# A change to a kernel

A Trainium2 kernel in raw Bass. Each change is traced through the code before it is run; then its result is given, and at the end why.

## The inputs

From the reference program:

~~~python
kernel_name = 'mk_seq_preln_d1_jaxref_r2_1cf509'
_drawn_inputs = setup_inputs
def setup_inputs(seed: int=0):
    np.random.seed(seed)
    _w = jnp.asarray
    def _L0_attn_setup():
        import jax, jax.numpy as jnp
        import numpy as np
        key = jax.random.key(seed)
        ks = jax.random.split(key, 5)
        B, S, D = (2, 1024, 512)
        scale = 0.02
        return {'x': jax.random.normal(ks[0], (B, S, D), dtype=jnp.float32), 'q_proj_weight': jax.random.normal(ks[1], (D, D), dtype=jnp.float32) * scale, 'k_proj_weight': jax.random.normal(ks[2], (D, D), dtype=jnp.float32) * scale, 'v_proj_weight': jax.random.normal(ks[3], (D, D), dtype=jnp.float32) * scale, 'o_proj_weight': jax.random.normal(ks[4], (D, D), dtype=jnp.float32) * scale}
    _L0_attn_in = _L0_attn_setup()
    def _L0_ffn_setup():
        import jax, jax.numpy as jnp
        import numpy as np
        FP8_MAX = 448.0
        def quant_fp8(x):
            amax = jnp.max(jnp.abs(x)).astype(jnp.float32)
            scale = jnp.minimum(FP8_MAX / jnp.maximum(amax, 1e-12), FP8_MAX)
            x_fp8 = jnp.clip(x * scale, -FP8_MAX, FP8_MAX).astype(jnp.float8_e4m3fn)
            return (x_fp8, 1.0 / scale)
        key = jax.random.key(seed)
        k1, k2, k3 = jax.random.split(key, 3)
        B, S, IN, OUT = (4, 4096, 512, 512)
        input = jax.random.normal(k1, (B, S, IN), dtype=jnp.float32)
        bound = 1.0 / np.sqrt(IN)
        weight = jax.random.uniform(k2, (OUT, IN), dtype=jnp.float32, minval=-bound, maxval=bound)
        bias = jax.random.uniform(k3, (OUT,), dtype=jnp.float32, minval=-bound, maxval=bound)
        return {'input': input, 'weight': weight, 'bias': bias}
    _L0_ffn_in = _L0_ffn_setup()
    _d = {'L0_attn_x': _L0_attn_in['x'], 'L0_attn_q_proj_weight': _L0_attn_in['q_proj_weight'], 'L0_attn_k_proj_weight': _L0_attn_in['k_proj_weight'], 'L0_attn_v_proj_weight': _L0_attn_in['v_proj_weight'], 'L0_attn_o_proj_weight': _L0_attn_in['o_proj_weight'], 'L0_ffn_weight': _L0_ffn_in['weight'], 'L0_ffn_bias': _L0_ffn_in['bias']}
    _x0 = _d['L0_attn_x']
    _d['L0_attn_x'] = jax.random.normal(jax.random.fold_in(jax.random.key(seed), 1), (8, 1024, 512), dtype=_x0.dtype)
    del _x0
    return _d
def setup_inputs(seed=0):
    import zlib
    import numpy as np
    out = dict(_drawn_inputs(seed))
    spreads = {}
    factors = {'L0_attn_q_proj_weight': 8.0,
     'L0_attn_k_proj_weight': 8.0,
     'L0_attn_v_proj_weight': 2.849,
     'L0_attn_o_proj_weight': 2.816,
     'L0_ffn_bias': 4.124}
    for name, (base, spread) in spreads.items():
        noise = np.random.default_rng([zlib.crc32(name.encode()), seed]).standard_normal(out[name].shape)
        drawn = base * np.exp(spread * noise) if base else spread * noise
        out[name] = jnp.asarray(drawn.astype(out[name].dtype))
    for name, factor in factors.items():
        out[name] = (out[name] * factor).astype(out[name].dtype)
    return out
~~~

## The kernel

This version passes the check below. Parts that the changes do not touch are left out, as marked.

~~~python
from contextlib import ExitStack
import concourse.bass as bass
from concourse import mybir
F32 = mybir.dt.float32
F32R = mybir.dt.float32r
BF16 = mybir.dt.bfloat16
U32 = mybir.dt.uint32
ALU = mybir.AluOpType
ACT = mybir.ActivationFunctionType
AX = mybir.AxisListType
B, S, D = 8, 1024, 512
HEADS = 16
HD = D // HEADS
P = 128
GH = P // HD
G = HEADS // GH
KC = D // P
QT = S // P
HALF = 512
TPH = HALF // P
TILES = B * QT
SCALE = HD ** -0.5
EPS = 1e-5
NEG = -3.0e38
MASKED = -1.0e30
KROWS = 3 * HD
STEPS = [(0, kt) for kt in range(TPH)] + [(1, kt) for kt in range(QT)]
NS = len(STEPS)
FIRST = (0, TPH)
LAST = (TPH - 1, NS - 1)
def first_column(s):
    qc, kt = STEPS[s]
    return max(0, kt - TPH * qc) * P
# ... lines 34 to 39 left out
MAX_UNITS = []
for half_of_q in range(2):
    for h in range(GH):
        for qt in range(half_of_q * TPH, (half_of_q + 1) * TPH):
            for kc in range(half_of_q + 1):
                last = kc == qt // TPH
# ... lines 46 to 115 stand in the diff
LAST_ITEMS, _ = counted(batch_order(False))
LAST_LN = {place: next(f for kind, g, i, f, *_ in items if (kind, i) == ("LB", QT - 1))
           for place, items in ((-1, FIRST_ITEMS), (G - 1, ITEMS))}
def build_kernel(nc, x, wq, wk, wv, wo, ffn_w, ffn_b, out):
    x_t = x.rearrange("b (t p) d -> (b t) p d", p=P)
# ... lines 121 to 126 stand in the diff
            return where.enter_context(nc.sbuf_tensor(name, shape, dt))
        def pb(where, name, shape, dt=F32):
            return where.enter_context(nc.psum_tensor(name, shape, dt))
        def sem(name):
            return ctx.enter_context(nc.semaphore(name))
        ident = sb(ctx, "ident", [P, P])
        ident_bf = sb(ctx, "ident_bf", [P, P], BF16)
# ... lines 134 to 140 stand in the diff
        w_rows = sb(mem, "w_rows", [P, 4, KC, D])
        w_high = sb(mem, "w_high", [P, 3, KC, D], F32R)
        w_low = sb(mem, "w_low", [P, 3, KC, D], F32R)
        bank = pb(mem, "w_bank", [P, 2, D])
# ... lines 145 to 149 left out
        with nc.Block() as block:
# ... lines 151 to 184 left out
            def _(act):
                for n, (w, c) in enumerate(units):
                    act.wait_ge(turned, n + 1)
                    to = w_high[:, w, c] if w < 3 else wo_T[:, c]
                    nc.scalar.activation(to, bank[:, n % 2], ACT.Copy).then_inc(high_out, 1)
            @block.vector
            def _(dve):
                for n, (w, c) in enumerate(units[:3 * KC]):
# ... lines 193 to 199 stand in the diff
        qk_part = sb(mem, "qk_part", [P, 2, 2, HALF], F32R)
        vT = sb(mem, "vT", [P, HALF])
        v_group = sb(mem, "v_group", [P, 2, QT, P])
        Qs = sb(mem, "Qs", [KROWS + 1, 2, GH, S], F32R)
        Ks = sb(mem, "Ks", [KROWS + 1, 2, GH, S], F32R)
# ... lines 205 to 226 stand in the diff
        fill_bank = pb(mem, "fill_bank", [P, 2, HALF])
        av_bank = pb(mem, "av_bank", [P, HALF])
        den_bank = pb(mem, "den_bank", [P, HALF])
        consts = sem("consts")
        ones_row = sem("ones_row")
        pool_passed, dve_passed, sp_passed = sem("pool_passed"), sem("dve_passed"), sem("sp_passed")
        scored = sem("scored")
        exp_done = sem("exp_done")
# ... lines 235 to 240 stand in the diff
        max_full = sem("max_full")
        max_free = sem("max_free")
        row_ready = sem("row_ready")
        fill_full = sem("fill_full")
        fill_free = [sem(f"fill_free{i}") for i in range(2)]
# ... lines 246 to 251 stand in the diff
        x_in_full = [sem(f"x_in_full{i}") for i in range(2)]
        bn_done = sem("bn_done")
        ln_stat_done = sem("ln_stat_done")
        eps_done = sem("eps_done")
        rstd_done = sem("rstd_done")
        x_norm_done = sem("x_norm_done")
        x_res_full = [sem(f"x_res_full{i}") for i in range(4)]
        x2_done = sem("x2_done")
# ... lines 260 to 266 stand in the diff
            return (BEFORE[0] + f) % 2, b * (PER_BATCH[0] // 2) + (BEFORE[0] + f) // 2
        def fill_count(b, f):
            return f + 1 if b is None else b * PER_BATCH[0] + (BEFORE[0] + f + 1)
        def high_count(b, h):
            return h + 1 if b is None else b * PER_BATCH[1] + (BEFORE[1] + h + 1)
        def bn_count(b, n):
            return n + 1 if b is None else b * PER_BATCH[2] + (BEFORE[2] + n + 1)
        def per_group(b, g, each, more):
            return (0 if b is None else b * (each * G)) + (each * g + more)
        def after(b, g):
# ... lines 277 to 282 stand in the diff
                body(b, ITEMS)
            body(B - 1, LAST_ITEMS)
        with nc.Block() as block:
            @block.gpsimd
            def _(pool):
# ... lines 288 to 291 left out
                nc.gpsimd.memset(mask[:], 0.0).then_inc(consts, 1)
                pool.wait_ge(consts, 1)
                nc.gpsimd.affine_select(out=mask[:], in_=mask[:], compare_op=ALU.is_ge, fill=MASKED, base=0,
                                        pattern=[[-1, P]], channel_multiplier=1).then_inc(consts, 1)
                nc.gpsimd.affine_select(out=mask_T[:], in_=mask_T[:], compare_op=ALU.is_ge, fill=MASKED, base=0,
# ... lines 297 to 313 stand in the diff
                            off = first_column(i)
                            pool.wait_ge(exp_done, per_group(b, g, GH * NS, GH * (i + 1) + 2))
                            pool.wait_ge(av_done, per_group(b, g, NS, FIRST[qc] + 1 + NS))
                            if ADDED.index(i) % (len(ADDED) // 2):
                                pool.wait_ge(added, per_group(b, g, len(ADDED), ADDED.index(i)))
                            for j in range(GH):
# ... lines 320 to 325 stand in the diff
                pe.wait_ge(consts, 3)
                pe.wait_ge(ones_row, 1)
                def fill_target(b, f):
                    bank, before = fill_no(b, f)
                    pe.wait_ge(fill_free[bank], before + 1)
                    return bank
# ... lines 332 to 351 stand in the diff
                            for t in range(TPH):
                                last = nc.tensor.transpose(fill_bank[:, bank, t * P:(t + 1) * P],
                                                           vT[:, t * P:(t + 1) * P], ident[:])
# ... lines 355 to 361 stand in the diff
                            if i == GH * TPH:
# ... lines 363 to 372 stand in the diff
                            nc.tensor.transpose(fill_bank[0:GH * QT, bank, 0:P], row_max[:],
                                                ident[:]).then_inc(fill_full, 1)
                        elif kind == "LB":
                            bank = fill_target(b, f)
                            pe.wait_ge(x_norm_done, next_batch_tiles(b, i) + 1)
                            for c in range(KC):
                                last = nc.tensor.transpose(fill_bank[:, bank, c * P:(c + 1) * P],
                                                           x_norm[:, i % 2, c * P:(c + 1) * P], ident[:])
# ... lines 381 to 387 stand in the diff
                            last.then_inc(fill_full, 1)
                        elif kind == "sc":
                            s, j = i
# ... lines 391 to 397 left out
                            last = nc.tensor.matmul(score_bank[:, j % 2, off:], Ks[:, g % 2, j, kt * P:(kt + 1) * P],
                                                    Qs[:, g % 2, j, q0 + off:q0 + HALF],
                                                    start=True, stop=not on_diagonal(s))
                            if on_diagonal(s):
                                last = nc.tensor.matmul(score_bank[:, j % 2, off:off + P], ident_bf[:], mask_T[:],
                                                        start=False, stop=True)
                            last.then_inc(scored, 1)
                        elif kind == "av":
                            qc, kt = STEPS[i]
                            off = first_column(i)
                            half_no = per_group(b, g, 2, qc)
                            if i in FIRST:
# ... lines 410 to 416 stand in the diff
                                last = nc.tensor.matmul(av_bank[rows, off:], v_group[:, g % 2, kt, rows],
                                                        tile[:, off:], start=i in FIRST, stop=i in LAST)
                            if i in DIRECT:
                                if i == LAST[1]:
                                    pe.wait_ge(added, per_group(b, g, len(ADDED), len(ADDED)))
                                    for j in range(GH):
                                        nc.tensor.matmul(den_bank[j * HD:(j + 1) * HD, :], ones[:], acc[:, 1, j],
                                                         start=False, stop=False)
                                for j in range(GH):
                                    last = nc.tensor.matmul(den_bank[j * HD:(j + 1) * HD, off:], ones[:],
# ... lines 427 to 435 stand in the diff
                                                        start=True, stop=True)
                            last.then_inc(den_done, 1)
                run(pe, work)
            @block.scalar
# ... lines 440 to 460 stand in the diff
                            gn = after(b, g)[1]
                            nc.scalar.activation(v_group[:, gn % 2, i * TPH:(i + 1) * TPH],
                                                 fill_bank[:, bank].rearrange("p (t c) -> p t c", t=TPH),
                                                 ACT.Copy).then_inc(v_done, 1)
                            act.wait_ge(v_done, per_group(*after(b, g), 2, i + 1))
                            act.sem_inc(fill_free[bank], 1)
# ... lines 467 to 471 left out
                        elif kind == "sc":
# ... lines 473 to 475 left out
                            if j == 0:
# ... lines 477 to 482 left out
                                else:
                                    k = RINGED.index(s)
                                    used = RINGED[k - 2] if k >= 2 else RINGED[k - 2] - NS
                                    act.wait_ge(av_done, per_group(b, g, NS, used + 1 + NS))
                                    if k >= 2 and used in ADDED:
                                        act.wait_ge(added, per_group(b, g, len(ADDED), ADDED.index(used) + 1))
                                    tile_of = probs[:, k % 2]
# ... lines 490 to 496 stand in the diff
                run(act, work)
# ... lines 498 to 505 stand in the diff
                nc.vector.memset(Ks[KROWS:KROWS + 1].bitcast(F32), 1.0).then_inc(ones_row, 1)
                dve.wait_ge(consts, 2)
                def low_part(b, item):
# ... lines 509 to 517 stand in the diff
                        cols = slice(i * P, (i + 1) * P)
                        nc.vector.tensor_tensor(xT[1][:, :, cols],
                                                fill_bank[:, bank].rearrange("p (c t) -> p c t", c=KC),
                                                xT[0][:, :, cols].bitcast(F32),
                                                ALU.subtract).then_inc(fill_free[bank], 1)
                    elif kind == "C":
                        dve.wait_ge(fill_full, fill_count(b, f))
# ... lines 525 to 587 stand in the diff
                            if i == 0:
                                dve.wait_ge(stats_saved, b + 1)
                            if i >= 2:
                                dve.wait_ge(x2_stat_done, b * QT + (i - 1))
                            dve.wait_ge(x_res_full[i % 4], b * 32 + 16 * (i // 4 + 1))
                            dve.wait_ge(fill_full, fill_count(b, f))
# ... lines 594 to 612 left out
            def _(sp):
                def load_x(b, i):
                    sp.sem_inc(sp_passed, 1)
                    sp.dma_start(x_in[:, i % 2], x_t[bass.ds(next_batch_tiles(b, i), 1)].rearrange(
                        "o p d -> p (o d)")).then_inc(x_in_full[i % 2], 16)
                for k in range(4):
                    sp.sem_inc(x2_stored[k], 1)
                def load_residual(b, i):
# ... lines 621 to 626 stand in the diff
                        load_x(b, 0)
                        load_x(b, 1)
# ... lines 629 to 649 stand in the diff
                        elif kind == "C":
                            gn = after(b, g)[1]
                            sp.wait_ge(fill_free[bank], before + 2)
                            for h in range(GH):
# ... lines 654 to 663 stand in the diff
                        elif kind == "sc" and g == G - 1 and i == (0, 0):
                            for k in range(4):
                                sp.wait_ge(x2_stored[k], b * 32 + 1)
                                sp.sem_inc(sp_passed, 1)
# ... lines 668 to 683 left out
def linear_block(nc, sb, pb, sem, x2_scratch, ffn_w, ffn_b, out_t, ident_bf, stats_all):
    UT = 2
    UNITS = TILES // UT
    SLOTS = 4
# ... lines 688 to 699 left out
        minus_half = sb(mem, "f_minus_half", [P, TILES])
        rstd = sb(mem, "f_rstd", [P, TILES])
        mul_col = sb(mem, "f_mul", [P, TILES])
        add_col = sb(mem, "f_add", [P, TILES])
        parts = sb(mem, "f_parts", [P, 4])
        amax = sb(mem, "f_amax", [P, 2])
        scale = sb(mem, "f_scale", [P, 2])
# ... lines 707 to 922 left out
def kernel(**inputs):
# ... lines 924 to 928 left out
    for name in _INS:
        a = _np.ascontiguousarray(inputs[name])
        arrays[f"in_{name}"] = a
        args.append(nc.dram_tensor(f"in_{name}", a.shape, mybir.dt.from_np(a.dtype), kind="ExternalInput").ap())
# ... lines 933 to 937 left out
~~~

## The check

Each version is built for the chip and then run in the instruction-level simulator with its race detector on. The run must end, and the outputs must be finite and agree with the reference within bounds. A version can fail by a data race, a semaphore race, a deadlock, NaN or inf, wrong values, a read of memory that it has not written, or a refusal by the build. The simulator fills memory that was never written with NaN and refuses most reads of bytes that still belong to an earlier tile. The race detector takes semaphore waits and drains, with what follows from them, as order. Queue order serves between TensorE's matmuls and transposes, except in the row-tile case below; on another engine it does not order a compute instruction's write after an earlier compute instruction's read, whatever the distance. It also counts as data races, when nothing orders them, two engines on one PSUM bank and 32-partition quadrant, reads included; two matmuls from different row tiles of one tiling mode into one bank and quadrant; and two Pool instructions in which different Q7 cores both read or both write the same 16 partitions, the cores being counted from each operand's start partition. A wait on an engine's compute instruction covers its earlier compute instructions. Most reads of SBUF or PSUM bytes last written under another tensor's name are refused, padding included.

## Change 1, to the kernel above

~~~diff
--- before.py
+++ after.py
@@ -46,70 +46,88 @@
                 MAX_UNITS.append((h, qt, kc, (qt - TPH * kc + 1) * P if last else HALF, last))
 NM = len(MAX_UNITS)
 PROJECTIONS = [(0, 0), (1, 0), (0, 1), (1, 1), (2, 0), (2, 1)]
-FILL = {0: "P0", 1: "P1", 2: "P2", 3: "P3 M4", 4: "M7", 5: "P4 M6", 6: "T0 M6", 7: "P5 M6",
-        8: "T1 M6", 9: "M7", 10: "M6", 11: "C0"}
-FILL_WITH_LN = {0: "P0", 1: "P1", 2: "P2", 3: "P3 M4", 4: "P4 M6", 5: "T0 P5 M5",
-                6: "LA0 LA1 T1 M6 LB0", 7: "LA2 M6 LB1", 8: "LA3 M3 LB2 LA4 M3 LB3",
-                9: "LA5 M7 LB4", 10: "LA6 M4 LB5 LA7 M4 LB6", 11: "C0 LB7"}
-def fill_items(text, done):
-    out = []
-    for word in text.split():
-        kind, n = word.rstrip("0123456789"), int(word.lstrip("PTMCLAB"))
-        if kind == "M":
-            out += [("M", done[0] + i) for i in range(n)]
-            done[0] += n
+PIECES = KC
+def spread(items, start, end):
+    return [(start + (end - start) * (n + 0.5) / len(items), item) for n, item in enumerate(items)]
+def projection(u):
+    return [("P", (u, piece)) for piece in range(PIECES)]
+def group_order(g, prepares, with_stats, with_ln):
+    placed = []
+    length = [HALF + 60 - first_column(s) for s in range(NS)]
+    at = [sum(length[:s]) / sum(length) for s in range(NS + 1)]
+    for s in range(NS):
+        for j, share in enumerate((0.0, 0.25, 0.55, 0.8)):
+            placed.append((at[s] + share * (at[s + 1] - at[s]), ("sc", g, (s, j))))
+        late = at[s] + 0.4 * (at[s + 1] - at[s])
+        if s > 0:
+            placed.append((late, ("av", g, s - 1)))
+        elif g > 0:
+            placed += [(late, ("av", g - 1, NS - 1)), (late + 1e-4, ("out", g - 1, 1)),
+                       (late + 2e-4, ("dout", g - 1, 1))]
+        if s - 1 == LAST[0]:
+            placed.append((late + 1e-4, ("out", g, 0)))
+    placed += [(at[6] + 1e-3, ("den", g, 0)), (at[6] + 1.1e-3, ("dout", g, 0))]
+    if g > 0:
+        placed += [(0.06, ("norm", g - 1, 0)), (0.14, ("norm", g - 1, 1))]
+    if g == G - 1:
+        placed.append((0.98, ("norm", g, 0)))
+    more = []
+    if with_stats:
+        more += spread([("LS", i) for i in range(QT)], 0.05, 0.90)
+    if prepares:
+        more += spread([x for u in range(4) for x in projection(u)], 0.0, Q_K_END)
+        if with_ln:
+            more.append((0.1, ("LR", 0)))
+            more += spread(projection(4), Q_K_END + 0.01, 0.36) + [(0.39, ("T", 0))]
+            more += spread(projection(5), 0.40, 0.45) + [(0.48, ("T", 1))]
+            for i in range(QT):
+                place = LN_START + LN_STEP * i
+                more += [(place, ("LA", i)), (place + 0.75 * LN_STEP, ("LB", i))]
         else:
-            out.append((kind, n))
-    return out
+            more += spread(projection(4), 0.42, 0.50) + [(0.55, ("T", 0))]
+            more += spread(projection(5), 0.60, 0.68) + [(0.73, ("T", 1))]
+        cost = [n + 70 for _, _, _, n, _ in MAX_UNITS]
+        for i in range(NM):
+            more.append((M_START + (M_END - M_START) * sum(cost[:i]) / sum(cost), ("M", i)))
+        more.append((M_END + 0.03, ("C", 0)))
+    placed += [(place, (kind, g, i)) for place, (kind, i) in more]
+    return [item for _, item in sorted(placed, key=lambda x: x[0])]
+Q_K_END = 0.30
+M_START, M_END = 0.36, 0.84
+LN_START, LN_STEP = 0.50, 0.06
 def batch_order(has_next):
     order = []
     for g in range(G):
-        prepares = has_next or g < G - 1
-        fill = (FILL_WITH_LN if g == G - 2 and has_next else FILL) if prepares else {}
-        done = [0]
-        for s in range(NS):
-            items = fill_items(fill.get(s, ""), done)
-            n = len(items)
-            part = [items[n * k // 4:n * (k + 1) // 4] for k in range(4)]
-            order += [("sc", g, (s, 0)), ("sc", g, (s, 1))]
-            order += [(k, g, i) for k, i in part[0]]
-            if s == 0 and g > 0:
-                order += [("av", g - 1, NS - 1), ("avev", g - 1, 1)]
-            if s > 0:
-                order += [("av", g, s - 1)]
-            if s - 1 == LAST[0]:
-                order += [("avev", g, 0)]
-            if s == 6:
-                order += [("den0", g, 0)]
-            order += [(k, g, i) for k, i in part[1]]
-            order += [("sc", g, (s, 2))]
-            order += [(k, g, i) for k, i in part[2]]
-            order += [("sc", g, (s, 3))]
-            order += [(k, g, i) for k, i in part[3]]
-            if s == 7:
-                order += [("norm", g, 0)]
-            if s == 1 and g > 0:
-                order += [("norm", g - 1, 1)]
-        assert not fill or done[0] == NM
-    order += [("av", G - 1, NS - 1), ("avev", G - 1, 1)]
-    order += [("O", G - 1, 0), ("O", G - 1, 1), ("norm", G - 1, 1)]
-    order += [("O", G - 1, tt) for tt in range(2, QT)] + [("stats", G - 1, 0)]
+        order += group_order(g, has_next or g < G - 1, has_next and g == G - 3, has_next and g == G - 2)
+    order += [("av", G - 1, NS - 1), ("out", G - 1, 1), ("dout", G - 1, 1)]
+    order += [("O", G - 1, 0), ("norm", G - 1, 1)]
+    order += [("O", G - 1, tt) for tt in range(1, QT)] + [("stats", G - 1, 0)]
     return order
 def first_order():
-    order = [("LA", -1, 0), ("LA", -1, 1)]
+    order = [("LS", -1, i) for i in range(QT)] + [("LR", -1, 0), ("LA", -1, 0)]
     for i in range(QT):
-        order += [("LB", -1, i)] + ([("LA", -1, i + 2)] if i + 2 < QT else [])
-    order += [("P", -1, i) for i in range(4)] + [("P", -1, 4), ("T", -1, 0), ("P", -1, 5), ("T", -1, 1)]
+        order += ([("LA", -1, i + 1)] if i + 1 < QT else []) + [("LB", -1, i)]
+    for u in range(6):
+        order += [(kind, -1, i) for kind, i in projection(u)]
+        if u >= 4:
+            order.append(("T", -1, u - 4))
     return order + [("M", -1, i) for i in range(NM)] + [("C", -1, 0)]
 F_KINDS = ("P", "T", "C", "LB", "O")
+def is_last_piece(kind, i):
+    return kind != "P" or i[1] == PIECES - 1
 def counted(order):
     f = high = bn = 0
     out = []
+    open_unit = False
     for kind, g, i in order:
+        assert not (open_unit and kind in F_KINDS and kind != "P")
         out.append((kind, g, i, f, high, bn))
-        f += kind in F_KINDS
-        high += kind == "LB" or (kind == "P" and i < 4)
-        bn += kind in ("LA", "O")
+        if kind == "P":
+            open_unit = not is_last_piece(kind, i)
+        if is_last_piece(kind, i):
+            f += kind in F_KINDS
+            high += kind == "LB" or (kind == "P" and i[0] < 4)
+            bn += kind in ("LS", "O")
     return out, (f, high, bn)
 FIRST_ITEMS, BEFORE = counted(first_order())
 ITEMS, PER_BATCH = counted(batch_order(True))
@@ -121,6 +139,7 @@
     out_t = out.rearrange("b (t p) d -> (b t) p d", p=P)
     w_scratch = nc.dram_tensor("w_scratch", (G, P, 6, KC, P), F32, kind="Internal").ap()
     x2_scratch = nc.dram_tensor("x2_scratch", (TILES, P, D), F32, kind="Internal").ap()
+    qk_scratch = nc.dram_tensor("qk_scratch", (4, 2, P, HALF), F32, kind="Internal").ap()
     ctx = ExitStack()
     with ctx:
         def sb(where, name, shape, dt=F32):
@@ -134,7 +153,7 @@
         wo_T = sb(ctx, "wo_T", [P, KC, D])
         stats_all = sb(ctx, "stats_all", [P, TILES, 4])
         weights_block(nc, sb, pb, sem, (wq, wk, wv, wo), ident, ident_bf, wo_T, w_scratch)
-        attention_block(nc, sb, pb, sem, x_t, x2_scratch, w_scratch, ident, ident_bf, wo_T, stats_all)
+        attention_block(nc, sb, pb, sem, x_t, x2_scratch, w_scratch, qk_scratch, ident, ident_bf, wo_T, stats_all)
         linear_block(nc, sb, pb, sem, x2_scratch, ffn_w, ffn_b, out_t, ident_bf, stats_all)
 def weights_block(nc, sb, pb, sem, weights, ident, ident_bf, wo_T, w_scratch):
     with ExitStack() as mem:
@@ -193,7 +212,7 @@
                     dve.wait_ge(high_out, n + 1)
                     nc.vector.tensor_tensor(w_low[:, w, c], bank[:, n % 2], w_high[:, w, c].bitcast(F32),
                                             ALU.subtract).then_inc(low_out, 1)
-def attention_block(nc, sb, pb, sem, x_t, x2_scratch, w_scratch, ident, ident_bf, wo_T, stats_all):
+def attention_block(nc, sb, pb, sem, x_t, x2_scratch, w_scratch, qk_scratch, ident, ident_bf, wo_T, stats_all):
     with ExitStack() as mem:
         xT = [sb(mem, f"xT_{part}", [P, KC, S], F32R) for part in ("high", "low")]
         w_group = sb(mem, "w_group", [P, 6, KC, P], F32R)
@@ -205,22 +224,21 @@
         probs = sb(mem, "probs", [P, 2, GH, HALF])
         acc = sb(mem, "acc", [P, 2, GH, HALF])
         attn_T = sb(mem, "attn_T", [P, G, S])
-        rec = sb(mem, "rec", [P, HALF])
+        den = sb(mem, "den", [P, 2, HALF])
         x_in = sb(mem, "x_in", [P, 2, D])
         x_norm = sb(mem, "x_norm", [P, 2, D])
         x_res = sb(mem, "x_res", [P, 4, D])
         ones = sb(mem, "ones", [P, HD])
-        mask = sb(mem, "mask", [P, P])
+        mask = sb(mem, "mask", [P, P], BF16)
         mask_T = sb(mem, "mask_T", [P, P], BF16)
-        masked = sb(mem, "masked", [P, 2, P])
-        maxima = sb(mem, "maxima", [P, 3, GH * QT])
+        maxima = sb(mem, "maxima", [P, 2, GH * QT])
         row_max = sb(mem, "row_max", [P, GH * QT])
         neg_max = sb(mem, "neg_max", [GH * QT, P], F32R)
         bn = sb(mem, "bn", [P, 2, 6])
-        ln_stat = sb(mem, "ln_stat", [P, 2, 2])
-        var_eps = sb(mem, "var_eps", [P, 1])
-        rstd = sb(mem, "rstd", [P, 2])
-        minus_half = sb(mem, "minus_half", [P, 1])
+        ln_stat = sb(mem, "ln_stat", [P, QT, 2])
+        var_eps = sb(mem, "var_eps", [P, QT])
+        rstd = sb(mem, "rstd", [P, QT])
+        minus_half = sb(mem, "minus_half", [P, QT])
         x2_stat = sb(mem, "x2_stat", [P, QT, 4])
         score_bank = pb(mem, "score_bank", [P, 2, HALF])
         max_bank = pb(mem, "max_bank", [P, 2, HALF])
@@ -235,6 +253,7 @@
         added = sem("added")
         av_done = sem("av_done")
         den_done = sem("den_done")
+        den_out = sem("den_out")
         rec_done = sem("rec_done")
         av_out = sem("av_out")
         normed = sem("normed")
@@ -246,6 +265,7 @@
         high_done = sem("high_done")
         vT_done = sem("vT_done")
         v_done = sem("v_done")
+        parked = [sem(f"parked{i}") for i in range(2)]
         stacked = [sem(f"stacked{i}") for i in range(2)]
         rows_in = sem("rows_in")
         w_in = sem("w_in")
@@ -260,7 +280,7 @@
         x2_stat_done = sem("x2_stat_done")
         stats_saved = sem("stats_saved")
         x2_stored = [sem(f"x2_stored{i}") for i in range(4)]
-        UNIT_DMAS = 16 * 3 * GH
+        UNIT_DMAS = 16 * 3
         def fill_no(b, f):
             if b is None:
                 return f % 2, f // 2
@@ -277,6 +297,8 @@
             return (0, 0) if b is None else (b, g + 1)
         def next_batch_tiles(b, i):
             return i if b is None else b * QT + (QT + i)
+        def x_in_count(b, n):
+            return (0 if b is None else (b + 1) * (16 * QT)) + 16 * (n // 2 + 1)
         def run(eng, body):
             body(None, FIRST_ITEMS)
             with eng.Fori(0, B - 1) as b:
@@ -297,17 +319,18 @@
                                         pattern=[[1, P]], channel_multiplier=-1).then_inc(consts, 1)
                 def work(b, items):
                     for kind, g, i, f, high, bnn in items:
-                        if kind == "LA":
-                            n = next_batch_tiles(b, i)
-                            if not (b is None and i == 0):
-                                pool.wait_ge(rstd_done, n)
-                            pool.wait_ge(ln_stat_done, n + 1)
+                        if kind == "LR":
+                            n = next_batch_tiles(b, 0)
+                            if b is not None:
+                                pool.wait_ge(rstd_done, b + 1)
+                                pool.wait_ge(x_norm_done, n)
+                            pool.wait_ge(ln_stat_done, n + QT)
                             pool.sem_inc(pool_passed, 1)
-                            nc.gpsimd.tensor_scalar(var_eps[:], ln_stat[:, i % 2, 1:2], EPS, None,
+                            nc.gpsimd.tensor_scalar(var_eps[:], ln_stat[:, :, 1], EPS, None,
                                                     ALU.add).then_inc(eps_done, 1)
-                            pool.wait_ge(eps_done, n + 1)
+                            pool.wait_ge(eps_done, 1 if b is None else b + 2)
                             pool.sem_inc(pool_passed, 1)
-                            nc.gpsimd.tensor_tensor(rstd[:, i % 2:i % 2 + 1], var_eps[:], minus_half[:],
+                            nc.gpsimd.tensor_tensor(rstd[:], var_eps[:], minus_half[:],
                                                     ALU.pow).then_inc(rstd_done, 1)
                         elif kind == "av" and i in ADDED:
                             qc = STEPS[i][0]
@@ -320,6 +343,11 @@
                                 last = nc.gpsimd.tensor_tensor(acc[:, qc, j, off:], acc[:, qc, j, off:],
                                                                probs[:, RINGED.index(i) % 2, j, off:], ALU.add)
                             last.then_inc(added, 1)
+                        elif kind == "norm":
+                            pool.wait_ge(rec_done, per_group(b, g, 2, i + 1 + 2))
+                            pool.wait_ge(av_out, per_group(b, g, 2, i + 2))
+                            part = attn_T[:, g, i * HALF:(i + 1) * HALF]
+                            nc.gpsimd.tensor_tensor(part, part, den[:, i], ALU.mult).then_inc(normed, 1)
                 run(pool, work)
             @block.tensor
             def _(pe):
@@ -332,20 +360,21 @@
                 def work(b, items):
                     for kind, g, i, f, high, bnn in items:
                         if kind == "P":
-                            w, half = PROJECTIONS[i]
-                            if i == 0:
+                            unit, c = i
+                            w, half = PROJECTIONS[unit]
+                            if i == (0, 0):
                                 pe.wait_ge(w_in, per_group(*after(b, g), 16, 16))
                                 if g in (-1, G - 1):
                                     ln_bank, before = fill_no(b, LAST_LN[g])
                                     pe.wait_ge(fill_free[ln_bank], before + 2)
-                            bank = fill_target(b, f)
+                            bank = fill_target(b, f) if c == 0 else fill_no(b, f)[0]
                             cols = slice(half * HALF, (half + 1) * HALF)
-                            for c in range(KC):
-                                for wp, xp in ((0, 0), (1, 0), (0, 1)):
-                                    last = nc.tensor.matmul(fill_bank[:, bank], w_group[:, 2 * w + wp, c],
-                                                            xT[xp][:, c, cols], start=(c == 0 and wp + xp == 0),
-                                                            stop=(c == KC - 1 and xp == 1))
-                            last.then_inc(fill_full, 1)
+                            for wp, xp in ((0, 0), (1, 0), (0, 1)):
+                                last = nc.tensor.matmul(fill_bank[:, bank], w_group[:, 2 * w + wp, c],
+                                                        xT[xp][:, c, cols], start=(c == 0 and wp + xp == 0),
+                                                        stop=(c == KC - 1 and xp == 1))
+                            if is_last_piece(kind, i):
+                                last.then_inc(fill_full, 1)
                         elif kind == "T":
                             bank = fill_target(b, f)
                             pe.wait_ge(vT_done, per_group(*after(b, g), 2, i + 1))
@@ -355,7 +384,7 @@
                             last.then_inc(fill_full, 1)
                         elif kind == "M":
                             bn_, gn = after(b, g)
-                            h, qt, kc, n, _ = MAX_UNITS[i]
+                            h, qt, kc, n, diagonal = MAX_UNITS[i]
                             if i == 0:
                                 for slot in range(2):
                                     pe.wait_ge(stacked[slot], per_group(bn_, gn, 2 * UNIT_DMAS, UNIT_DMAS))
@@ -363,10 +392,14 @@
                                 for slot in range(2):
                                     pe.wait_ge(stacked[slot], per_group(bn_, gn, 2 * UNIT_DMAS, 2 * UNIT_DMAS))
                             pe.wait_ge(max_free, per_group(bn_, gn, NM, i + 1))
-                            nc.tensor.matmul(max_bank[:, i % 2, 0:n],
-                                             Qs[0:KROWS, gn % 2, h, qt * P:(qt + 1) * P],
-                                             Ks[0:KROWS, gn % 2, h, kc * HALF:kc * HALF + n],
-                                             start=True, stop=True).then_inc(max_full, 1)
+                            last = nc.tensor.matmul(max_bank[:, i % 2, 0:n],
+                                                    Qs[0:KROWS, gn % 2, h, qt * P:(qt + 1) * P],
+                                                    Ks[0:KROWS, gn % 2, h, kc * HALF:kc * HALF + n],
+                                                    start=True, stop=not diagonal)
+                            if diagonal:
+                                last = nc.tensor.matmul(max_bank[:, i % 2, n - P:n], ident_bf[:], mask[:],
+                                                        start=False, stop=True)
+                            last.then_inc(max_full, 1)
                         elif kind == "C":
                             bank = fill_target(b, f)
                             pe.wait_ge(row_ready, per_group(*after(b, g), 1, 1))
@@ -381,7 +414,7 @@
                             last.then_inc(fill_full, 1)
                         elif kind == "O":
                             bank = fill_target(b, f)
-                            pe.wait_ge(normed, b * (2 * G) + (2 * G + i // TPH))
+                            pe.wait_ge(normed, b * (2 * G) + (2 * G + 1 + i // TPH))
                             for c in range(G):
                                 last = nc.tensor.matmul(fill_bank[:, bank], attn_T[:, c, i * P:(i + 1) * P],
                                                         wo_T[:, c], start=(c == 0), stop=(c == G - 1))
@@ -410,7 +443,7 @@
                                 pe.wait_ge(av_out, half_no + 1)
                             pe.wait_ge(exp_done, per_group(b, g, GH * NS, GH * (i + 1) + 2))
                             if i == DIRECT[0]:
-                                pe.wait_ge(rec_done, half_no + 1)
+                                pe.wait_ge(den_out, half_no + 1)
                             for j in range(GH):
                                 tile = acc[:, qc, j] if i in FIRST else probs[:, RINGED.index(i) % 2, j]
                                 rows = slice(j * HD, (j + 1) * HD)
@@ -427,9 +460,8 @@
                                                             probs[:, RINGED.index(i) % 2, j, off:],
                                                             start=i == DIRECT[0], stop=i == LAST[1])
                             last.then_inc(av_done, 1)
-                        elif kind == "den0":
-                            half_no = per_group(b, g, 2, 0)
-                            pe.wait_ge(rec_done, half_no + 1)
+                        elif kind == "den":
+                            pe.wait_ge(den_out, per_group(b, g, 2, 1))
                             pe.wait_ge(added, per_group(b, g, len(ADDED), TPH - 1))
                             for j in range(GH):
                                 last = nc.tensor.matmul(den_bank[j * HD:(j + 1) * HD, :], ones[:], acc[:, 0, j],
@@ -440,21 +472,23 @@
             def _(act):
                 act.sem_inc(exp_done, 2)
                 act.sem_inc(av_out, 1)
+                act.sem_inc(den_out, 1)
                 def work(b, items):
                     for kind, g, i, f, high, bnn in items:
                         if kind in F_KINDS:
                             bank, before = fill_no(b, f)
-                        if kind == "P":
+                        if kind == "P" and is_last_piece(kind, i):
                             act.wait_ge(fill_full, fill_count(b, f))
-                            if i < 4:
-                                bn_, gn = after(b, g)
-                                if not (g < 0 and i < 2):
-                                    act.wait_ge(stacked[i % 2], per_group(bn_, gn, 2 * UNIT_DMAS, i // 2 * UNIT_DMAS))
-                                nc.scalar.activation(qk_part[:, i % 2, 0], fill_bank[:, bank],
+                            unit = i[0]
+                            bn_, gn = after(b, g)
+                            if unit < 4:
+                                if not (g < 0 and unit < 2):
+                                    act.wait_ge(parked[unit % 2], per_group(bn_, gn, 2 * 16, unit // 2 * 16))
+                                nc.scalar.activation(qk_part[:, unit % 2, 0], fill_bank[:, bank],
                                                      ACT.Copy).then_inc(high_done, 1)
                             else:
                                 nc.scalar.activation(vT[:], fill_bank[:, bank], ACT.Copy).then_inc(vT_done, 1)
-                                act.wait_ge(vT_done, per_group(*after(b, g), 2, i - 4 + 1))
+                                act.wait_ge(vT_done, per_group(bn_, gn, 2, unit - 4 + 1))
                                 act.sem_inc(fill_free[bank], 1)
                         elif kind == "T":
                             act.wait_ge(fill_full, fill_count(b, f))
@@ -490,7 +524,14 @@
                             act.wait_ge(scored, per_group(b, g, GH * NS, GH * s + j + 1))
                             nc.scalar.activation(tile_of[:, j, off:], score_bank[:, j % 2, off:], ACT.Exp,
                                                  scale=SCALE).then_inc(exp_done, 1)
-                        elif kind == "avev":
+                        elif kind == "dout":
+                            if i == 0:
+                                act.wait_ge(den_done, per_group(b, g, 1, 2))
+                            else:
+                                act.wait_ge(av_done, per_group(b, g, NS, NS + NS))
+                            act.wait_ge(normed, per_group(b, g, 2, i + 1))
+                            nc.scalar.activation(den[:, i], den_bank[:], ACT.Copy).then_inc(den_out, 1)
+                        elif kind == "out":
                             act.wait_ge(av_done, per_group(b, g, NS, LAST[i] + 1 + NS))
                             nc.scalar.activation(attn_T[:, g, i * HALF:(i + 1) * HALF], av_bank[:],
                                                  ACT.Copy).then_inc(av_out, 1)
@@ -498,8 +539,8 @@
             @block.vector
             def _(dve):
                 dve.sem_inc(max_free, 2)
-                dve.sem_inc(rec_done, 1)
-                dve.sem_inc(normed, 1)
+                dve.sem_inc(rec_done, 2)
+                dve.sem_inc(normed, 2)
                 dve.sem_inc(stats_saved, 1)
                 dve.sem_inc(fill_free[0], 1)
                 dve.sem_inc(fill_free[1], 1)
@@ -509,9 +550,10 @@
                     kind, g, i, f, high, bnn = item
                     bank, before = fill_no(b, f)
                     if kind == "P":
+                        slot = i[0] % 2
                         dve.wait_ge(high_done, high_count(b, high))
-                        nc.vector.tensor_tensor(qk_part[:, i % 2, 1], fill_bank[:, bank],
-                                                qk_part[:, i % 2, 0].bitcast(F32),
+                        nc.vector.tensor_tensor(qk_part[:, slot, 1], fill_bank[:, bank],
+                                                qk_part[:, slot, 0].bitcast(F32),
                                                 ALU.subtract).then_inc(fill_free[bank], 1)
                     elif kind == "LB":
                         dve.wait_ge(high_done, high_count(b, high))
@@ -525,63 +567,49 @@
                         nc.vector.tensor_scalar(neg_max[:], fill_bank[0:GH * QT, bank, 0:P], -1.0, None,
                                                 ALU.mult).then_inc(fill_free[bank], 1)
                 def work(b, items):
+                    transposed_in = {}
                     waiting = []
                     for item in items:
                         kind, g, i, f, high, bnn = item
-                        if waiting and (kind in F_KINDS or kind == "sc"):
+                        if waiting and (kind in F_KINDS or kind in ("sc", "av", "norm")):
                             low_part(b, waiting.pop())
-                        if kind == "LA":
-                            n = next_batch_tiles(b, i)
-                            dve.wait_ge(x_in_full[i % 2], (0 if b is None else (b + 1) * (8 * QT)) + 16 * (i // 2 + 1))
-                            if not (b is None and i < 2):
-                                dve.wait_ge(x_norm_done, n - 1)
+                        if kind == "LS":
+                            dve.wait_ge(x_in_full[i % 2], x_in_count(b, i))
+                            if i >= 2:
+                                dve.wait_ge(ln_stat_done, next_batch_tiles(b, i) - 1)
                             nc.vector.bn_stats(bn[:, i % 2], x_in[:, i % 2]).then_inc(bn_done, 1)
                             dve.wait_ge(bn_done, bn_count(b, bnn))
                             dve.sem_inc(dve_passed, 1)
-                            nc.vector.bn_aggr(ln_stat[:, i % 2], bn[:, i % 2]).then_inc(ln_stat_done, 1)
+                            nc.vector.bn_aggr(ln_stat[:, i], bn[:, i % 2]).then_inc(ln_stat_done, 1)
+                        elif kind == "LA":
+                            if i == 0:
+                                dve.wait_ge(rstd_done, 1 if b is None else b + 2)
+                            if i >= 2:
+                                dve.wait_ge(fill_full, fill_count(b, transposed_in[i - 2]))
+                            dve.wait_ge(x_in_full[i % 2], x_in_count(b, QT + i))
+                            nc.vector.tensor_scalar(x_norm[:, i % 2], x_in[:, i % 2], ln_stat[:, i, 0:1],
+                                                    rstd[:, i:i + 1], ALU.subtract,
+                                                    ALU.mult).then_inc(x_norm_done, 1)
                         elif kind == "LB":
-                            n = next_batch_tiles(b, i)
-                            dve.wait_ge(rstd_done, n + 1)
-                            nc.vector.tensor_scalar(x_norm[:, i % 2], x_in[:, i % 2], ln_stat[:, i % 2, 0:1],
-                                                    rstd[:, i % 2:i % 2 + 1], ALU.subtract,
-                                                    ALU.mult).then_inc(x_norm_done, 1)
+                            transposed_in[i] = f
                             waiting.append(item)
-                        elif kind == "P" and i < 4:
+                        elif kind == "P" and is_last_piece(kind, i) and i[0] < 4:
                             waiting.append(item)
                         elif kind == "M":
                             bn_, gn = after(b, g)
-                            h, qt, kc, n, last = MAX_UNITS[i]
-                            full = n - P if last else n
+                            h, qt, kc, n, _ = MAX_UNITS[i]
                             col = h * QT + qt
-                            if last:
-                                dve.wait_ge(max_free, per_group(bn_, gn, NM, i - 1 + 2))
                             dve.wait_ge(max_full, per_group(bn_, gn, NM, i + 1))
-                            if full:
-                                ins = nc.vector.tensor_reduce(maxima[:, kc, col:col + 1], max_bank[:, i % 2, 0:full],
-                                                              AX.X, ALU.max)
-                            elif last:
-                                dve.sem_inc(dve_passed, 1)
-                            if last:
-                                ins = nc.vector.tensor_tensor_reduce(
-                                    out=masked[:, i % 2], in0=max_bank[:, i % 2, full:n], in1=mask[:], scale=1.0, scalar=NEG,
-                                    op0=ALU.add, op1=ALU.max, accum_out=maxima[:, 2, col:col + 1])
-                            ins.then_inc(max_free, 1)
+                            nc.vector.tensor_reduce(maxima[:, kc, col:col + 1], max_bank[:, i % 2, 0:n],
+                                                    AX.X, ALU.max).then_inc(max_free, 1)
                         elif kind == "C":
                             dve.wait_ge(max_free, per_group(*after(b, g), NM, NM + 2))
                             nc.vector.tensor_reduce(row_max[:], maxima[:].rearrange("p a n -> p n a"), AX.X,
                                                     ALU.max).then_inc(row_ready, 1)
                             waiting.append(item)
                         elif kind == "norm":
-                            if i == 0:
-                                dve.wait_ge(den_done, per_group(b, g, 1, 2))
-                            else:
-                                dve.wait_ge(av_done, per_group(b, g, NS, NS + NS))
-                            dve.wait_ge(normed, per_group(b, g, 2, i + 1))
-                            nc.vector.reciprocal(rec[:], den_bank[:]).then_inc(rec_done, 1)
-                            dve.wait_ge(rec_done, per_group(b, g, 2, i + 2))
-                            dve.wait_ge(av_out, per_group(b, g, 2, i + 2))
-                            part = attn_T[:, g, i * HALF:(i + 1) * HALF]
-                            nc.vector.tensor_tensor(part, part, rec[:], ALU.mult).then_inc(normed, 1)
+                            dve.wait_ge(den_out, per_group(b, g, 2, i + 2))
+                            nc.vector.reciprocal(den[:, i], den[:, i]).then_inc(rec_done, 1)
                         elif kind == "O":
                             bank, before = fill_no(b, f)
                             x2 = x_res[:, i % 4]
@@ -621,6 +649,15 @@
                     sp.sem_inc(sp_passed, 1)
                     sp.dma_start(x_res[:, i % 4], x_t[bass.ds(b * QT + i, 1)].rearrange(
                         "o p d -> p (o d)")).then_inc(x_res_full[i % 4], 16)
+                def stack_unit(group, unit):
+                    bn_, gn = group
+                    w, half = PROJECTIONS[unit]
+                    sp.wait_ge(parked[unit % 2], per_group(bn_, gn, 2 * 16, (unit // 2 + 1) * 16))
+                    for n, part in enumerate(((0, 1, 0), (0, 0, 1))[w]):
+                        sp.dma_start((Qs, Ks)[w][n * HD:(n + 1) * HD, gn % 2, :,
+                                                 half * HALF:(half + 1) * HALF].bitcast(F32),
+                                     qk_scratch[unit, part].rearrange("(h c) t -> c h t", h=GH)
+                                     ).then_inc(stacked[unit % 2], 16)
                 def work(b, items):
                     if b is None:
                         sp.dma_start(w_group[:].bitcast(F32), w_scratch[0]).then_inc(w_in, 16)
@@ -629,21 +666,18 @@
                     for kind, g, i, f, high, bnn in items:
                         if kind in F_KINDS:
                             bank, before = fill_no(b, f)
-                        if kind == "P" and i < 4:
-                            gn = after(b, g)[1]
-                            w, half = PROJECTIONS[i]
-                            if g >= 0 and i == 0:
+                        if kind == "P" and is_last_piece(kind, i) and i[0] < 4:
+                            unit = i[0]
+                            if g >= 0 and unit == 0:
                                 sp.wait_ge(scored, per_group(b, g, GH * NS, 1))
                             sp.wait_ge(fill_free[bank], before + 2)
-                            stack = (Qs, Ks)[w]
-                            parts = ((0, 1, 0), (0, 0, 1))[w]
-                            for n, part in enumerate(parts):
-                                for h in range(GH):
-                                    sp.dma_start(stack[n * HD:(n + 1) * HD, gn % 2, h,
-                                                       half * HALF:(half + 1) * HALF].bitcast(F32),
-                                                 qk_part[h * HD:(h + 1) * HD, i % 2, part].bitcast(F32)
-                                                 ).then_inc(stacked[i % 2], 16)
-                        elif kind == "P" and i == 5:
+                            sp.dma_start(qk_scratch[unit].rearrange("a p t -> p a t"),
+                                         qk_part[:, unit % 2].bitcast(F32)).then_inc(parked[unit % 2], 16)
+                            if unit > 0:
+                                stack_unit(after(b, g), unit - 1)
+                            if unit == 3:
+                                stack_unit(after(b, g), unit)
+                        elif kind == "P" and i == (5, PIECES - 1):
                             sp.wait_ge(fill_full, fill_count(b, f))
                             if b is None or not (isinstance(b, int) and b == B - 1 and g == G - 2):
                                 sp.dma_start(w_group[:].bitcast(F32), w_scratch[(g + 2) % G]).then_inc(w_in, 16)
@@ -654,10 +688,13 @@
                                 sp.dma_start(
                                     Qs[KROWS:KROWS + 1, gn % 2, h, :].bitcast(F32).rearrange("p (t q) -> p t q", t=QT),
                                     neg_max[h * QT:(h + 1) * QT, :].bitcast(F32)).then_inc(rows_in, 16)
-                        elif kind == "LB" and i + 2 < QT:
+                        elif kind == "LS":
+                            sp.wait_ge(bn_done, bn_count(b, bnn))
+                            load_x(b, (i + 2) % QT)
+                        elif kind == "LA" and i + 2 < QT:
                             sp.wait_ge(x_norm_done, next_batch_tiles(b, i) + 1)
                             load_x(b, i + 2)
-                        elif kind == "sc" and g == G - 2 and i == (0, 0) and items is ITEMS:
+                        elif kind == "sc" and g == 0 and i == (0, 0) and items is ITEMS:
                             sp.wait_ge(x_norm_done, b * QT + QT)
                             load_x(b, 0)
                             load_x(b, 1)
~~~

### Trace

1. The diff in order, no judgement yet.
 - Order builder: projections split into 4 pieces; new items LS, LR, out, dout, den. `counted` advances f only on a last piece.
 - `qk_scratch` is added in DRAM. `rec` becomes `den` [P,2,HALF]. `mask` is BF16, `masked` goes, and `maxima` has 2 planes. `ln_stat`, `var_eps`, `rstd` and `minus_half` are per tile. `den_out` and `parked[2]` are added; `UNIT_DMAS` becomes 48.
 - Pool: one LR per batch, and the norm multiply.
 - PE: P by pieces, mask matmul in `max_bank`, new counts.
 - ACT: waits on `parked`, copies `den_bank`. DVE: LS, LA, M, reciprocal in `den`.
 - SP: Q/K parts go to `qk_scratch`, then to Qs/Ks; x loaded twice per batch.

2. Can another fill item break into an open projection? Without LN, units 0 to 3 lie in 0.0 to 0.30, unit 4 in 0.42 to 0.50, T0 at 0.55, unit 5 in 0.60 to 0.68, T1 at 0.73, C at 0.87. With LN, unit 4 ends by 0.36, T0 is at 0.39, unit 5 ends by 0.45, and LB0 is at 0.545. The assert holds. All pieces of a unit carry the same f. `start` is true only for c=0, (0,0); M, sc and av use other banks, so the accumulation bits of the fill bank survive.

3. Fill parity: per batch 4*(6+2+1)+8 LB+8 O = 52, even, so `PER_BATCH[0] // 2` is exact. BEFORE[0] = 8+9 = 17. Closed.

4. Do x_in counts agree? In the batch loop slot 0 gets one load from sc(0,0), four from LS and three from LA: 8 loads, 128. `x_in_count` adds 16*QT = 128 per batch. LS i=0 waits for 16, LA i=0 waits for 16*(8//2+1) = 80, its fifth load. An overwrite after LS waits for `bn_done`; one after LA waits for `x_norm_done`.

5. LR: for b None it waits `ln_stat_done` >= 8; for b=0 it waits `rstd_done` >= 1, `x_norm_done` >= 8, `ln_stat_done` >= 16, `eps_done` >= 2. LA 0 waits `rstd_done` >= 2. LA i>=2 waits for the transposes of LB i-2 before overwriting its `x_norm` slot. LS i>=2 waits `ln_stat_done` past tile i-2 before reusing `bn`. The initialization of `minus_half` stands in omitted lines.

6. den, with k = 2g+i. `den_out` starts at 1 and is k+2 after dout k; DVE waits k+2. `rec_done` starts at 2 and is k+3 after; Pool waits k+3. `normed` starts at 2; dout k waits k+1, which is norm k-2, the last reader of that slot. PE waits `den_out` >= k+1 before a new start in `den_bank`, so dout k-1 has left the bank. O 0 waits b*8+9, which norm (3,0) with k=6 produces; O 4 waits 10. Pool reads only SBUF here. Placement: dout(g-1,1) at about 0.043 precedes norm(g-1,0) at 0.06, and den(g,0) precedes dout(g,0). No cycle appears.

7. Mask: `ident_bf` times BF16 `mask` adds column q,k of the mask onto the last P columns of the open group. PE waited for `consts` >= 3, which covers the earlier mask select. Maxima plane kc receives the whole width n; the unused plane-1 columns rely on an initial fill in omitted lines. The row_max read precedes later maxima writes through `row_ready`, PE and `max_full`.

8. Parking: units 0 and 2 use slot 0. ACT for unit 2 waits `parked[0]` >= 16, so the first store from `qk_part` is complete before the overwrite. SP waits `parked` >= 16 for `stack_unit(0)` and >= 32 for `stack_unit(2)`. The two park increments are therefore ordered. Shape: "(h c) t -> c h t" gives [32,4,512], matching the destination, with partitions on dim 0.

9. Is `qk_scratch` safe across groups? The next unit 0 waits for the first `scored` of group g on PE. Earlier in the PE queue M waited both `stacked` slots at 2*48 for the stacks filling that group. The DRAM reads are finished. Closed.

10. Do the `stacked` waits still name one set of increments? Previously ACT, before filling slot 0 for unit 2, waited `stacked[i % 2]` at `i // 2 * UNIT_DMAS`, so unit 0's copies had all landed before unit 2's could be issued. That wait is gone; `parked` replaces it. First group: SP issues park 0; park 1 then stack 0 (three DMAs, +48 to `stacked[0]`); park 2 then stack 1 (+48 to `stacked[1]`); park 3, stack 2 (+48 to `stacked[0]`), stack 3 (+48 to `stacked[1]`).

11. Does anything between stack 0 and stack 2 wait for stack 0? SP waits `fill_free` and `parked`. `fill_free` comes from DVE after ACT; ACT's Q/K path waits only `fill_full` and `parked`. PE's P pieces wait `w_in` and `fill_free`. The first `stacked` wait in this group is PE's M i=0, after all P pieces. Nothing orders stack 2 behind completion of stack 0, nor stack 3 behind stack 1.

12. PE at M i=0 waits `stacked[0]` >= 48 and `stacked[1]` >= 48, while 96 increments may be in flight on each. Part of stack 0 and part of stack 2 can make 48. The Trainium skill's DMA page says that two DMAs in flight on one semaphore can satisfy a wait before the first has landed, and that queue order does not order completion. M i=0 to i=15 read Qs half 0 and Ks half 0, which that count no longer proves written. The wait at i=16 for 96 is full and sound, but comes too late for those 16 units. The same occurs in every prepared group: M starts at 0.36 after all Q/K pieces, and position in the order does not wait for a DMA.

13. Weighing: counts for LN, den, P pieces and x loads close. The fault is the intermediate `stacked` wait at 48, which increments of either unit can meet, on every schedule that issues stack 2 without a wait for stack 0. The underlying data would also be unprotected, but the ambiguous wait comes before the matmul's read. The forecast is a semaphore race at M i=0 of the first preparation.

Verdict before the run: it fails with a semaphore race (chance of passing: 11 in 100).

### Result

The version passed the check.

## Why change 1 passed

A near version failed with a data race:

~~~text
RaceCondition: Single-core race (core 0)
WRITE(qk_scratch) without proper synchronization with prior op READ(qk_scratch) that updates stacked0 to 48, but this WRITE only waited on stacked0 >= 0. Both are SDMA packets (numbered per (queue, engine) ring, over the whole run, in the order their producers registered them): prior is packets on HWDGE queue of SP (qSPDynamicHW) engines 0,1,2,3,4,5,6,7,8,9,10,11,12,13,14,15 (#49 on engine 0); current is packets on HWDGE queue of SP (qSPDynamicHW) engines 0,1,2,3,4,5,6,7,8,9,10,11,12,13,14,15 (#50 on engine 0): the two DMAs spray these bytes over their engines differently (or the simulator doe [cut]
[cut]
~~~

From that version to this one:

~~~diff
--- before.py
+++ after.py
@@ -140,5 +140,5 @@
     w_scratch = nc.dram_tensor("w_scratch", (G, P, 6, KC, P), F32, kind="Internal").ap()
     x2_scratch = nc.dram_tensor("x2_scratch", (TILES, P, D), F32, kind="Internal").ap()
-    qk_scratch = nc.dram_tensor("qk_scratch", (2, 2, P, HALF), F32, kind="Internal").ap()
+    qk_scratch = nc.dram_tensor("qk_scratch", (4, 2, P, HALF), F32, kind="Internal").ap()
     ctx = ExitStack()
     with ctx:
@@ -657,5 +657,5 @@
                         sp.dma_start((Qs, Ks)[w][n * HD:(n + 1) * HD, gn % 2, :,
                                                  half * HALF:(half + 1) * HALF].bitcast(F32),
-                                     qk_scratch[unit % 2, part].rearrange("(h c) t -> c h t", h=GH)
+                                     qk_scratch[unit, part].rearrange("(h c) t -> c h t", h=GH)
                                      ).then_inc(stacked[unit % 2], 16)
                 def work(b, items):
@@ -672,5 +672,5 @@
                                 sp.wait_ge(scored, per_group(b, g, GH * NS, 1))
                             sp.wait_ge(fill_free[bank], before + 2)
-                            sp.dma_start(qk_scratch[unit % 2].rearrange("a p t -> p a t"),
+                            sp.dma_start(qk_scratch[unit].rearrange("a p t -> p a t"),
                                          qk_part[:, unit % 2].bitcast(F32)).then_inc(parked[unit % 2], 16)
                             if unit > 0:
~~~

The riskiest place is the reuse of `qk_scratch`. SP issues park 0, park 1, stack 0, park 2, stack 1, park 3, stack 2, stack 3. In the near version, `qk_scratch[unit % 2]` made park 2 overwrite the plane that stack 0 was still reading. Its only waits were `fill_free` and, earlier, `parked`, never `stacked`. The message fits: a write that "only waited on stacked0 >= 0" against a read that "updates stacked0 to 48", adjacent packets #49 and #50, likely stack 0's third DMA and park 2. With `(4, 2, P, HALF)` and `qk_scratch[unit]`, no unit shares a plane within a group. Across groups, the M waits for 96 on both slots precede `scored`, and SP waits for `scored` before unit 0.

The count of 48 is also sound. Park 2 follows stack 0 on SP's queue, and `stack_unit(2)` waits for `parked[0]` at 32. The deciding rule is from the Trainium skill's DMA page: a completion increment is a strongly ordered write, landing after every earlier write of that SDMA engine. Park 2 has 128 as its slowest dim on the SBUF side, and 128 on the rearranged DRAM side, so k = 16 covers every engine. Stack 0's increments have therefore landed before stack 2 starts. Park 3 does the same for stack 1 and stack 3. The pass agrees; a chip run is not run.

The trace in hindsight. The forecast was wrong. Step 11 went wrong with "Nothing orders stack 2 behind completion of stack 0, nor stack 3 behind stack 1." It looked only for a wait naming `stacked` and treated `parked` as covering the park alone. Its own step 10 lists park 2 after stack 0 and before stack 2, while `sp.wait_ge(parked[unit % 2], per_group(bn_, gn, 2 * 16, (unit // 2 + 1) * 16))` asks for 32 before stack 2. With a 16-engine park, the strongly ordered increment carries stack 0 with it.

Step 12 is false for the same reason: 96 increments cannot be in flight on one slot when 48 is tested. It used the page's warning about shared semaphores without applying the ordering rule of the same page. Step 13 inherits the error. Step 9 closed the reuse across groups correctly, but no step asked whether two units inside one group share a scratch plane, which was the near version's fault.

To carry over. When a direct wait on a shared DMA semaphore is removed, check whether a later DMA of the same queue on the same SDMA engines is waited for in full before the next increments; its strongly ordered completion may cover the earlier DMAs for whatever waits on it. It does not hold back that later DMA's own write into a DRAM plane that an earlier DMA is still reading, where the two DMAs spray these bytes over their engines differently.
